# A change to a kernel

A Trainium2 kernel in raw Bass. Each change is traced through the code before it is run; then its result is given, and at the end why.

## The inputs

From the reference program:

~~~python
kernel_name = 'mk_prb_d1_jaxref_r8_a93fec'
_drawn_inputs = setup_inputs
def setup_inputs(seed: int=0):
    np.random.seed(seed)
    _w = jnp.asarray
    def _L0_attn_setup():
        import jax, jax.numpy as jnp
        import numpy as np
        import math
        FEATURE_DIM = 128
        NUM_HEADS = 16
        HEAD_SIZE = FEATURE_DIM // NUM_HEADS
        key = jax.random.key(seed)
        ks = jax.random.split(key, 5)
        B, T, C = (4, 256, FEATURE_DIM)
        scale = 1.0 / math.sqrt(C)
        x = jax.random.normal(ks[0], (B, T, C), dtype=jnp.float32)
        W_qkv = jax.random.uniform(ks[1], (3 * C, C), jnp.float32, -scale, scale)
        b_qkv = jax.random.uniform(ks[2], (3 * C,), jnp.float32, -scale, scale)
        W_out = jax.random.uniform(ks[3], (C, C), jnp.float32, -scale, scale)
        b_out = jax.random.uniform(ks[4], (C,), jnp.float32, -scale, scale)
        return {'x': x, 'W_qkv': W_qkv, 'b_qkv': b_qkv, 'W_out': W_out, 'b_out': b_out}
    _L0_attn_in = _L0_attn_setup()
    def _L0_ffn_setup():
        import jax, jax.numpy as jnp
        import numpy as np
        BLOCK = 16
        _GRID = jnp.array([0.0, 0.5, 1.0, 1.5, 2.0, 3.0, 4.0, 6.0], dtype=jnp.float32)
        _MID = jnp.array([0.25, 0.75, 1.25, 1.75, 2.5, 3.5, 5.0], dtype=jnp.float32)
        def fp4_quant_dequant(x):
            shape = x.shape
            xb = x.reshape(shape[:-1] + (shape[-1] // BLOCK, BLOCK))
            scale = jnp.max(jnp.abs(xb), axis=-1, keepdims=True) / 6.0
            scale = jnp.maximum(scale, jnp.float32(1e-12))
            xn = xb / scale
            idx = jnp.searchsorted(_MID, jnp.abs(xn))
            q = _GRID[idx] * jnp.sign(xn) * scale
            return q.reshape(shape)
        def fp4_linear(x, w):
            xq = fp4_quant_dequant(x)
            wq = fp4_quant_dequant(w)
            return jnp.einsum('bsk,nk->bsn', xq, wq)
        key = jax.random.key(seed)
        k1, k2, k3, k4 = jax.random.split(key, 4)
        H, I = (128, 352)
        x = jax.random.normal(k1, (4, 512, H), dtype=jnp.float32)
        w_gate = jax.random.normal(k2, (I, H), dtype=jnp.float32) * 0.02
        w_up = jax.random.normal(k3, (I, H), dtype=jnp.float32) * 0.02
        w_down = jax.random.normal(k4, (H, I), dtype=jnp.float32) * 0.02
        return {'x': x, 'w_gate': w_gate, 'w_up': w_up, 'w_down': w_down}
    _L0_ffn_in = _L0_ffn_setup()
    _d = {'L0_attn_x': _L0_attn_in['x'], 'L0_attn_W_qkv': _L0_attn_in['W_qkv'], 'L0_attn_b_qkv': _L0_attn_in['b_qkv'], 'L0_attn_W_out': _L0_attn_in['W_out'], 'L0_attn_b_out': _L0_attn_in['b_out'], 'L0_ffn_w_gate': _L0_ffn_in['w_gate'], 'L0_ffn_w_up': _L0_ffn_in['w_up'], 'L0_ffn_w_down': _L0_ffn_in['w_down']}
    _x0 = _d['L0_attn_x']
    _d['L0_attn_x'] = jax.random.normal(jax.random.fold_in(jax.random.key(seed), 1), (4, 1024, 128), dtype=_x0.dtype)
    del _x0
    return _d
def setup_inputs(seed=0):
    import zlib
    import numpy as np
    out = dict(_drawn_inputs(seed))
    spreads = {}
    factors = {'L0_attn_W_qkv': 3.095,
     'L0_ffn_w_gate': 5.652,
     'L0_ffn_w_up': 5.494,
     'L0_ffn_w_down': 5.517,
     'L0_attn_b_qkv': 3.08}
    for name, (base, spread) in spreads.items():
        noise = np.random.default_rng([zlib.crc32(name.encode()), seed]).standard_normal(out[name].shape)
        drawn = base * np.exp(spread * noise) if base else spread * noise
        out[name] = jnp.asarray(drawn.astype(out[name].dtype))
    for name, factor in factors.items():
        out[name] = (out[name] * factor).astype(out[name].dtype)
    return out
~~~

## The kernel

This version passes the check below. Parts that the changes do not touch are left out, as marked.

~~~python
from contextlib import ExitStack
import concourse.bass as bass
from concourse import mybir
F32 = mybir.dt.float32
BF16 = mybir.dt.bfloat16
I32 = mybir.dt.int32
ALU = mybir.AluOpType
ACT = mybir.ActivationFunctionType
AX_X = mybir.AxisListType.X
P = 128
B, T, C = 4, 1024, 128
H, HS = 16, 8
FF = 352
BLOCK = 16
TILES = B * T // P
BT = T // P
CT = 4
CW = CT * P
CHUNKS = TILES // CT
HG = 4
GB = H // HG
GROUPS = B * GB
FT = [(0, 128), (128, 128), (256, 96)]
EPS = 1e-5
SCALE = HS ** -0.5
QPART = [0, 0, 1, 1, 0, 2]
KPART = [0, 1, 0, 1, 2, 0]
NPAIR = len(QPART)
KROWS = NPAIR * HS
MROWS = 3
QROWS = KROWS + 2 * MROWS
HALF_Q = 16
STEPS = 2 * BT
LEAD = 12
PSLOTS = 4
STACK_DMAS = 4
QSTEPS = 9
HSTEPS = 6
def wait(eng, sem, value):
    if not (isinstance(value, int) and value <= 0):
        eng.wait_ge(sem, value)
def build(nc, x, wqkv, bqk_in, bv_in, wout, bout, wgate, wup, wdown, out):
    x_t = x.rearrange("b (n p) c -> p (b n) c", p=P)
    out_t = out.rearrange("b (n p) c -> p (b n) c", p=P)
    stacks_dram = nc.dram_tensor("stacks_dram", (2, 2, 2 * GROUPS, QROWS, 2 * CW), BF16).ap()
    o_dram = nc.dram_tensor("o_dram", (GROUPS, P, T), F32).ap()
    rden_dram = nc.dram_tensor("rden_dram", (GROUPS, HG, T), F32).ap()
    rowmax_dram = nc.dram_tensor("rowmax_dram", (2, MROWS, 32, P), BF16).ap()
    with ExitStack() as ctx:
        def sb(name, shape, dt):
            return ctx.enter_context(nc.sbuf_tensor(name, shape, dt))
        def sem(name):
            return ctx.enter_context(nc.semaphore(name))
        bank = [ctx.enter_context(nc.psum_tensor(f"bank{i}", [P, 512], F32)) for i in range(2)]
        mxbank = [ctx.enter_context(nc.psum_tensor(f"mxbank{i}", [P, 1024], F32)) for i in range(2)]
        obank = [ctx.enter_context(nc.psum_tensor(f"obank{i}", [P, 512], F32)) for i in range(2)]
        ident = sb("ident", [P, P], F32)
        probs = sb("probs", [P, PSLOTS, HG, 512], F32)
        late = sb("late", [P, 2, B, T], F32)
        oT, rdenT = late[:, 0, :, :], late[:, 1, :, :]
        rooms = {"probs": [probs[:, :, :, :].rearrange("p a b t -> p (a b t)"), 0],
                 "late": [late[:, :, :, :].rearrange("p a b t -> p (a b t)"), 0]}
        def carve(of, n, m):
            room = rooms[of]
            at = room[1]
            room[1] += n * m
            assert room[1] <= room[0].shape[1]
            return room[0][:, at:at + n * m].rearrange("p (n m) -> p n m", n=n)
# ... lines 69 to 75 left out
        wqkvT = sb("wqkvT", [P, 3, P], F32)
# ... lines 77 to 80 left out
        WN = 6 * P + FF
# ... lines 82 to 88 left out
        xnT = carve("late", 2, CW)
        xqT = carve("late", 2, CW)
        qk_f = carve("late", 2, CW)
        qk_r = carve("late", 2, CW)
        qk_p = sb("qk_p", [P, 2, 2, 3, CW], BF16)
        silu = carve("probs", CT, FF)
        up = carve("probs", CT, FF)
# ... lines 96 to 103 left out
        kst = sb("kst", [P, 2, 2, 2, 2, 512], BF16)
        minus_ones = sb("minus_ones", [MROWS, 2 * T], BF16)
        v_g = sb("v_g", [P, 2, BT, HG, 32], F32)
# ... lines 107 to 111 left out
        o_e = sb("o_e", [P, 2, 512], F32)
        den = sb("den", [P, 2, HG * T // P], F32)
        rden = sb("rden", [P, 2, HG * T // P], F32)
        res = sb("res", [P, 2, CT, P], F32)
# ... lines 116 to 125 left out
        part1, rem1, part2, part3 = sem("part1"), sem("rem1"), sem("part2"), sem("part3")
        parts_out = [sem(f"parts_out{half}") for half in range(2)]
        gate_up_psum, gate_up_evac, h_ready, hq_ready = sem("gate_up_psum"), sem("gate_up_evac"), sem("h_ready"), sem("hq_ready")
# ... lines 129 to 135 left out
        score_psum, probs_ready, pv_done, o_evac, vg_ready = sem("score_psum"), sem("probs_ready"), sem("pv_done"), sem("o_evac"), sem("vg_ready")
        o_out, den_in, rden_ready, rden_out = sem("o_out"), sem("den_in"), sem("rden_ready"), sem("rden_out")
        oT_in, att_ready, proj_psum = [sem(f"oT_in{b}") for b in range(B)], sem("att_ready"), sem("proj_psum")
        out_ready, out_done = sem("out_ready"), [sem(f"out_done{half}") for half in range(2)]
        def blocks(ap):
            return ap.rearrange("p (n k) -> p n k", k=BLOCK)
        class Steps:
            def __init__(self, dve, base):
                self.dve, self.count = dve, base
            def __call__(self, ins):
                ins.then_inc(quant_step, 1)
                self.count = self.count + 1
                self.dve.wait_ge(quant_step, self.count)
        def block_scales(step, src, n, scales, done):
            am, sc, r0, rs = (scales[:, i, 0:n] for i in range(4))
            step(nc.vector.tensor_reduce(am, blocks(src), AX_X, ALU.max, apply_absolute_value=True))
            step(nc.vector.tensor_scalar(sc, am, 1.0 / 6.0, 1e-12, ALU.mult, ALU.max))
            step(nc.vector.reciprocal(r0, sc))
            last = nc.vector.tensor_scalar(rs, r0, 1.0 - 2.0 ** -23, None, ALU.mult)
            if done is None:
                step(last)
            else:
                last.then_inc(done, 1)
        def times_scale(engine, dst, src, scale, n):
            return engine.tensor_tensor(blocks(dst), blocks(src), scale.unsqueeze(2).to_broadcast([P, n, BLOCK]), ALU.mult)
        def round_scaled(step, a, b, done):
            step(nc.vector.tensor_scalar(b.bitcast(I32), a.bitcast(I32), 0x7F800000, None, ALU.bitwise_and))
            step(nc.vector.tensor_scalar(b, b, 1.0, 1.5 * 2.0 ** 22, ALU.max, ALU.mult))
            step(nc.vector.tensor_tensor(a, a, b, ALU.add))
            last = nc.vector.tensor_tensor(a, a, b, ALU.subtract)
            if done is None:
                step(last)
            else:
                last.then_inc(done, 1)
        def quantise(step, src, dst, n, tmp, scales, done):
            a, b = tmp[:, 0, 0:n * BLOCK], tmp[:, 1, 0:n * BLOCK]
            block_scales(step, src, n, scales, None)
            step(times_scale(nc.vector, a, src, scales[:, 3, 0:n], n))
            round_scaled(step, a, b, None)
            times_scale(nc.vector, dst, a, scales[:, 1, 0:n], n).then_inc(done, 1)
        HB = CT * FF // BLOCK
        def flat_h(half):
            return h[:, half, :, :].rearrange("p n f -> p (n f)")
        block = ctx.enter_context(nc.Block())
        @block.sync
        def _(sp):
            for i in range(4):
                rows = slice(i * TILES // 4, (i + 1) * TILES // 4)
                sp.dma_start(x_all[:, rows, :], x_t[:, rows, :]).then_inc(x_in[i // 2], 16)
            sp.dma_start(wqkvT[:, :, :], wqkv).then_inc(b_in, 16)
            sp.dma_start(woutT[:, :], wout).then_inc(b_in, 16)
            sp.dma_start(bqk[:, :], bqk_in).then_inc(b_in, 16)
# ... lines 188 to 190 left out
            for i, w in enumerate((wgate, wup)):
                for j, (f0, rows) in enumerate(FT):
                    at = (3 * i + j) * P
                    sp.dma_start(w_nat[0:rows, at:at + P], w[f0:f0 + rows, :]).then_inc(w_in, 16)
            sp.dma_start(w_nat[:, 6 * P:WN], wdown).then_inc(w_in, 16)
            sp.wait_ge(init_ok, 1)
            for par in range(2):
                for p in range(2):
                    row = KROWS + MROWS * p
                    sp.dma_start(kst[row:row + MROWS, par, p, :, :, :], minus_ones[:, :]).then_inc(ones_in, 16)
            for half in range(2):
                sp.dma_start(stacks_dram[0, half, 0:2 * GROUPS:2, KROWS:QROWS, :],
                             kst[64:64 + GROUPS * 3, 0, :, half, :, :]).then_inc(zeros_out, 16)
            def store_parts(b, half):
                c = b * 2 + half
                for qk, order in enumerate((QPART, KPART)):
                    sp.wait_ge(part3, c * 2 + qk + 1)
                    for j, part in enumerate(order):
                        dst = stacks_dram[qk, half, bass.ds(b * (2 * GB), 2 * GB), HS * j:HS * (j + 1), :]
                        sp.dma_start(dst, qk_p[:, half, qk, part, :]).then_inc(parts_out[half], 16)
            with sp.Fori(0, B) as b:
                for half in range(2):
# ... lines 213 to 215 left out
            def load_stacks(G, par):
                for p in range(2):
                    sp.dma_start(kst[64 * p:64 * p + KROWS, par, p, :, :, :],
                                 stacks_dram[1, :, G * 2 + p, 0:KROWS, :].rearrange("h r t -> r h t")).then_inc(stacks_in, 16)
                for p, rows in ((0, QROWS), (1, KROWS)):
                    sp.dma_start(qst[64 * p:64 * p + rows, par, :, :, :],
                                 stacks_dram[0, :, G * 2 + p, 0:rows, :].rearrange("h r t -> r h t")).then_inc(stacks_in, 16)
            def max_rows(G, half, par):
                u = G * 2 + half
                sp.wait_ge(mrow_ready, u + 1)
                for j in range(MROWS):
                    dst = rowmax_dram[half, j, :, :].rearrange("n (a t) -> a n t", a=4)
                    sp.dma_start(dst, mrow[:, half, j, :]).then_inc(mrow_out, 16)
                sp.wait_ge(mrow_out, (u + 1) * (MROWS * 16))
                src = rowmax_dram[half, :, 0:HALF_Q, :].rearrange("j (p n) t -> p j (n t)", p=2)
                sp.dma_start(qst[KROWS:QROWS, par, half, :, :], src).then_inc(qrow_in, 16)
            def store_sums(G, half):
                sp.wait_ge(o_evac, G * 2 + half + 1)
                sp.dma_start(o_dram[G, :, half * 512:(half + 1) * 512], o_e[:, half, :]).then_inc(o_out, 16)
            def flat(dram, G):
                return dram[G, :, :].rearrange("h (a t) -> (h a) t", t=HG * T // P)
            def load_dens(G, par):
                wait(sp, o_out, (G + 1) * 32)
                src = o_dram[G, HS:P:32, :].rearrange("h (a t) -> h a t", t=HG * T // P)
                sp.dma_start(den[:, par, :], src).then_inc(den_in, 16)
            def store_rdens(G, par):
                sp.wait_ge(rden_ready, G + 1)
                sp.dma_start(flat(rden_dram, G), rden[:, par, :]).then_inc(rden_out, 16)
            def load_batch(b):
                src = o_dram[b * GB:(b + 1) * GB, :, :].rearrange("g (k r) t -> (g k) r t", r=32)[:, 0:HS, :]
                sp.dma_start(oT[:, b, :], src).then_inc(oT_in[b], 16)
                rd = rden_dram[b * GB:(b + 1) * GB, :, :].rearrange("g h t -> (g h) t")
                sp.dma_start(rdenT[:, b, :], rd.unsqueeze(1).to_broadcast([H, HS, T])).then_inc(oT_in[b], 16)
            def group(G, par, first, last):
                if not last:
                    wait(sp, score_psum, G * (STEPS * HG))
                    load_stacks(G + 1, 1 - par)
                if not first:
                    store_sums(G - 1, 1)
                max_rows(G, 1, par)
                if not first:
                    load_dens(G - 1, 1 - par)
                if last:
                    for b in range(B - 1):
                        load_batch(b)
                store_sums(G, 0)
                if not first:
                    store_rdens(G - 1, 1 - par)
                if not last:
                    max_rows(G + 1, 0, 1 - par)
# ... lines 266 to 275 left out
            store_rdens(GROUPS - 1, 1)
            sp.wait_ge(rden_out, 16 * GROUPS)
            load_batch(B - 1)
        @block.gpsimd
        def _(pool):
            nc.gpsimd.memset(w_nat[:, 0:6 * P], 1.0).then_inc(wpad_ok, 1)
            nc.gpsimd.memset(ident[:, :], 0.0).then_inc(ident_z, 1)
            pool.wait_ge(ident_z, 1)
            nc.gpsimd.affine_select(out=ident[:, :], in_=ident[:, :], compare_op=ALU.not_equal, fill=1.0,
                                    base=0, pattern=[[-1, P]], channel_multiplier=1).then_inc(ident_ok, 1)
# ... lines 286 to 290 left out
            nc.gpsimd.memset(v_all[:, :, :, :, HS:HS + 1], 1.0)
            nc.gpsimd.memset(v_g[:, :, :, :, :], 0.0).then_inc(init_ok, 1)
            def scale_h(c, half):
                pool.wait_ge(h_scales, c + 1)
                times_scale(nc.gpsimd, h_tmp[:, 0, :], flat_h(half), amax_h[:, 3, :], HB).then_inc(h_scaled, 1)
            def restore_h(c, half):
                pool.wait_ge(h_rounded, c + 1)
                times_scale(nc.gpsimd, hq[half][:, :, :].rearrange("p n f -> p (n f)"), h_tmp[:, 0, :],
                            amax_h[:, 1, :], HB).then_inc(hq_ready, 1)
            def add_ffn(c):
                pool.wait_ge(bias_added, c + 1)
                pool.wait_ge(ffn_ready, c + 1)
                xs = x_all[:, bass.ds(c * CT, CT), :]
                nc.gpsimd.tensor_tensor(xs, xs, ffn[:, :].rearrange("p (n c) -> p n c", n=CT),
                                        ALU.add).then_inc(res_ready, 1)
            def chunk(b, half, lag):
                c = b * 2 + half
                if lag == 2:
                    restore_h(c - 2, half)
                pool.wait_ge(xn_ready, c + 1)
                xs = x_all[:, bass.ds(c * CT, CT), :]
                nc.gpsimd.tensor_tensor(xs, xs, bout_b[:, :].unsqueeze(1).to_broadcast([P, CT, P]),
                                        ALU.add).then_inc(bias_added, 1)
                if lag:
                    scale_h(c - 1, 1 - half)
                for qk in range(2):
                    pool.wait_ge(part2, c * 2 + qk + 1)
                    nc.gpsimd.tensor_tensor(qk_p[:, half, qk, 2, :], qk_r[:, qk, :], qk_p[:, half, qk, 1, :],
                                            ALU.subtract).then_inc(part3, 1)
                if lag == 2:
                    add_ffn(c - 2)
                pool.wait_ge(gate_up_evac, (c + 1) * CT)
                nc.gpsimd.tensor_tensor(h[:, half, :, :], silu[:, :, :], up[:, :, :], ALU.mult).then_inc(h_ready, 1)
            pool.wait_ge(b_in, 80)
            chunk(0, 0, 0)
            chunk(0, 1, 1)
            with pool.Fori(1, B) as b:
                chunk(b, 0, 2)
                chunk(b, 1, 2)
            restore_h(CHUNKS - 2, 0)
            scale_h(CHUNKS - 1, 1)
            restore_h(CHUNKS - 1, 1)
            add_ffn(CHUNKS - 2)
            add_ffn(CHUNKS - 1)
            def group_values(G, par):
                wait(pool, pv_done, (G - 1) * STEPS)
                nc.gpsimd.tensor_copy(v_g[:, par, :, :, 0:HS + 1], v_all[:, G, :, :, :]).then_inc(vg_ready, 1)
            def max_parts(G, half):
                u = G * 2 + half
                steps = u * 3
                pool.wait_ge(mxT_ready, u + 1)
                wait(pool, qrow_in, (u - 1) * 16)
                nc.gpsimd.tensor_tensor(mrow[:, half, 0, :], mxT[:, half, :], zero32[:, :], ALU.add).then_inc(max_step, 1)
                pool.wait_ge(max_step, steps + 1)
                nc.gpsimd.tensor_tensor(mrem[:, half, :], mxT[:, half, :], mrow[:, half, 0, :],
                                        ALU.subtract).then_inc(max_step, 1)
                pool.wait_ge(max_step, steps + 2)
                nc.gpsimd.tensor_tensor(mrow[:, half, 1, :], mrem[:, half, :], zero32[:, :], ALU.add).then_inc(max_step, 1)
                pool.wait_ge(max_step, steps + 3)
                nc.gpsimd.tensor_tensor(mrow[:, half, 2, :], mrem[:, half, :], mrow[:, half, 1, :],
                                        ALU.subtract).then_inc(mrow_ready, 1)
            def group(G, par, last):
                if not last:
                    group_values(G + 1, 1 - par)
                max_parts(G, 1)
                if not last:
                    max_parts(G + 1, 0)
            pool.wait_ge(v_ready, CHUNKS * CT)
            group_values(0, 0)
            max_parts(0, 0)
# ... lines 361 to 366 left out
        def _(dve):
# ... lines 368 to 381 left out
            nc.vector.tensor_tensor(dsq, mdif, mdif, ALU.mult)
            nc.vector.tensor_scalar(sv, ssum, 1.0 / C, EPS, ALU.mult, ALU.add).then_inc(stat_step, 1)
            dve.wait_ge(stat_step, 6)
            nc.vector.scalar_tensor_tensor(out=varE[:, :], in0=dsq, scalar=0.25, in1=sv, op0=ALU.mult,
# ... lines 386 to 389 left out
            dve.wait_ge(rstd_step, 2)
            nc.vector.tensor_tensor(r1, r0, r0, ALU.mult).then_inc(rstd_step, 1)
            dve.wait_ge(rstd_step, 3)
            nc.vector.scalar_tensor_tensor(out=r2, in0=r1, scalar=-0.5, in1=varE[:, :], op0=ALU.mult,
                                           op1=ALU.mult).then_inc(rstd_step, 1)
            dve.wait_ge(rstd_step, 4)
            nc.vector.scalar_tensor_tensor(out=r3, in0=r2, scalar=1.5, in1=r0, op0=ALU.add,
                                           op1=ALU.mult).then_inc(rstd_step, 1)
            dve.wait_ge(rstd_step, 5)
            dve.wait_ge(b_in, 80)
            dve.wait_ge(init_ok, 1)
            def steps_before(c):
                return 2 * QSTEPS + (c - 1) * (QSTEPS + HSTEPS)
            def scales_h(c, half, step):
                dve.wait_ge(h_ready, c + 1)
                wait(dve, hq_ready, c)
                block_scales(step, flat_h(half), HB, amax_h, h_scales)
            def round_h(c, step):
                dve.wait_ge(h_scaled, c + 1)
                round_scaled(step, h_tmp[:, 0, :], h_tmp[:, 1, :], h_rounded)
            def chunk(b, half, first=False):
                c = b * 2 + half
                wait(dve, xnT_psum, c - 1)
                for k in range(CT):
                    t = c * CT + k
                    s = nc.vector.tensor_scalar(xn[:, half, k * P:(k + 1) * P], x_all[:, t, :],
                                                mean[:, bass.ds(t, 1)], rstd[:, 3, bass.ds(t, 1)], ALU.subtract, ALU.mult)
                s.then_inc(xn_ready, 1)
                dve.wait_ge(xn_ready, c + 1)
                wait(dve, xqT_psum, c - 1)
                step = Steps(dve, 0 if first else steps_before(c))
                quantise(step, xn[:, half, :], xq[:, half, :], CW // BLOCK, q_tmp, amax, xq_ready)
                if first:
                    dve.wait_ge(w_in, 16 * 7)
                    dve.wait_ge(wpad_ok, 1)
                    quantise(step, w_nat[:, :], w_nat[:, :], WN // BLOCK, h_tmp, amax_h, wq_ready)
                else:
                    scales_h(c - 1, 1 - half, step)
                for qk in range(2):
                    dve.wait_ge(part1, c * 2 + qk + 1)
                    wait(dve, part3, c * 2)
                    nc.vector.tensor_tensor(qk_r[:, qk, :], qk_f[:, qk, :], qk_p[:, half, qk, 0, :],
                                            ALU.subtract).then_inc(rem1, 1)
                dve.wait_ge(v_psum, (c + 1) * CT)
                for k in range(CT):
                    dst = v_all[:, bass.ds(b * GB, GB), half * CT + k, :, 0:HS]
                    src = obank[1][:, k * P:(k + 1) * P]
                    nc.vector.tensor_tensor(dst, src.rearrange("p (g h d) -> p g h d", g=GB, d=HS),
                                            bv_b[:, :].rearrange("p (g h d) -> p g h d", g=GB, d=HS),
                                            ALU.add).then_inc(v_ready, 1)
                if not first:
                    round_h(c - 1, step)
            chunk(0, 0, True)
# ... lines 443 to 449 left out
            def maxima(G, half, lo, hi):
                for n in range(lo, hi):
                    col = (n % 2) * 8 + (n // 2 % 2) * 4 + n // 4
                    dve.wait_ge(max_psum, G * 32 + half * 16 + n + 1)
                    nc.vector.tensor_reduce(mx[:, half, col:col + 1], mxbank[n % 2][:, :], AX_X,
                                            ALU.max).then_inc(max_read, 1)
            def turn_maxima(G, half):
                u = G * 2 + half
                dve.wait_ge(max_read, u * 16 + 16)
                wait(dve, mrow_ready, u - 1)
                nc.vector.transpose(mxT[:, half, :], mx[:, half, :]).then_inc(mxT_ready, 1)
            def reciprocals(G, par):
                dve.wait_ge(den_in, (G + 1) * 16)
                nc.vector.reciprocal(rden[:, par, :], den[:, par, :]).then_inc(rden_ready, 1)
            def group(G, par, first, last):
                maxima(G, 1, 8, 16)
                turn_maxima(G, 1)
                if last:
                    reciprocals(G - 1, 1 - par)
                if not last:
                    maxima(G + 1, 0, 0, 16)
                    if not first:
                        reciprocals(G - 1, 1 - par)
                    turn_maxima(G + 1, 0)
                    maxima(G + 1, 1, 0, 8)
# ... lines 475 to 482 left out
            def batch(b):
                dve.wait_ge(oT_in[b], 32)
                for half in range(2):
                    tok = slice(half * 512, (half + 1) * 512)
                    nc.vector.tensor_tensor(oT[:, b, tok], oT[:, b, tok], rdenT[:, b, tok], ALU.mult).then_inc(att_ready, 1)
                for half in range(2):
                    c = b * 2 + half
                    dve.wait_ge(proj_psum, (c + 1) * CT)
                    wait(dve, out_done[half], b * 16)
                    nc.vector.tensor_tensor(res[:, half, :, :], obank[half][:, :].rearrange("p (n c) -> p n c", n=CT),
                                            x_all[:, c * CT:(c + 1) * CT, :], ALU.add).then_inc(out_ready, 1)
            dve.wait_ge(res_ready, CHUNKS)
            for b in range(B):
                if b == B - 1:
                    reciprocals(GROUPS - 1, 1)
                batch(b)
        @block.scalar
        def _(act):
            act.wait_ge(rstd_step, 1)
            nc.scalar.activation(std[:, :], varE[:, :], ACT.Sqrt).then_inc(std_ready, 1)
            def weights_turned():
                for i in range(9):
                    act.wait_ge(wt_ready, i + 1)
                    rows = P
                    if i < 6:
                        rows = FT[i % 3][1]
                        dst, kp = wguT[:, i // 3, FT[i % 3][0]:FT[i % 3][0] + rows], P
                    else:
                        kp = FT[i - 6][1]
                        dst = wdT[0:kp, i - 6, :]
                    nc.scalar.activation(dst, mxbank[i % 2][0:kp, 0:rows], ACT.Copy).then_inc(wt_copied, 1)
            act.wait_ge(b_in, 80)
            def ffn_out(c):
                for k in range(CT):
                    n = c * CT + k
                    act.wait_ge(hqT_psum, n + 1)
                    if k >= 2:
                        act.wait_ge(down_done, n - 1)
                    src = (bank[1], obank[0])[k % 2]
                    nc.scalar.activation(hqT[:, k % 2, 0:2 * P], src[:, 0:2 * P], ACT.Copy)
                    nc.scalar.activation(hqT[0:96, k % 2, 2 * P:3 * P], src[0:96, 2 * P:3 * P],
                                         ACT.Copy).then_inc(hqT_ready, 1)
                act.wait_ge(down_done, (c + 1) * CT)
                if isinstance(c, int) and c == CHUNKS - 1:
                    act.wait_ge(res_ready, CHUNKS - 1)
                    out_bank = obank[1][:, :]
                else:
                    act.wait_ge(h_ready, c + 2)
                    out_bank = mxbank[0][:, 512:1024]
                nc.scalar.activation(ffn[:, :], out_bank, ACT.Copy).then_inc(ffn_ready, 1)
            def chunk(b, half, first=False, lag=True):
                c = b * 2 + half
                act.wait_ge(xnT_psum, c + 1)
                wait(act, v_psum, (c - 1) * CT)
                nc.scalar.activation(xnT[:, half, :], bank[0][:, :], ACT.Copy).then_inc(xnT_ready, 1)
                for qk in range(2):
                    act.wait_ge(qk_psum, c * 2 + qk + 1)
                    wait(act, rem1, c * 2)
                    nc.scalar.activation(qk_f[:, qk, :], (bank[1], obank[0])[qk][:, :], ACT.Identity,
                                         bias=bqk[:, qk:qk + 1]).then_inc(qk_evac, 1)
                for qk in range(2):
                    act.wait_ge(qk_evac, c * 2 + qk + 1)
                    wait(act, parts_out[half], b * (2 * NPAIR * 16))
                    nc.scalar.activation(qk_p[:, half, qk, 0, :], qk_f[:, qk, :], ACT.Copy).then_inc(part1, 1)
                if first:
                    weights_turned()
                if lag:
                    ffn_out(c - 2)
                act.wait_ge(xqT_psum, c + 1)
                wait(act, gate_up_psum, (c - 1) * CT)
                nc.scalar.activation(xqT[:, half, :], bank[0][:, :], ACT.Copy).then_inc(xqT_ready, 1)
                for k in range(CT):
                    act.wait_ge(gate_up_psum, c * CT + k + 1)
                    wait(act, h_ready, c)
                    nc.scalar.activation(silu[:, k, :], mxbank[k % 2][:, 0:FF], ACT.Silu)
                    nc.scalar.activation(up[:, k, :], mxbank[k % 2][:, 512:512 + FF], ACT.Copy).then_inc(gate_up_evac, 1)
                for qk in range(2):
                    act.wait_ge(rem1, c * 2 + qk + 1)
                    nc.scalar.activation(qk_p[:, half, qk, 1, :], qk_r[:, qk, :], ACT.Copy).then_inc(part2, 1)
            chunk(0, 0, True, False)
            chunk(0, 1, False, False)
            with act.Fori(1, B) as b:
                chunk(b, 0)
                chunk(b, 1)
            ffn_out(CHUNKS - 2)
            ffn_out(CHUNKS - 1)
            def exps(G, s):
                for k in range(HG):
                    n = G * (STEPS * HG) + s * HG + k
                    act.wait_ge(score_psum, n + 1)
                    if k == 0:
                        wait(act, pv_done, G * STEPS + s - PSLOTS + 1)
                    nc.scalar.activation(probs[:, slot(G, s), k, :], bank[k % 2][:, :], ACT.Exp,
                                         scale=SCALE).then_inc(probs_ready, 1)
            def evacuate(G, half):
                act.wait_ge(pv_done, G * STEPS + (half + 1) * BT)
                wait(act, o_out, (G * 2 + half) * 16)
                nc.scalar.activation(o_e[:, half, :], obank[half][:, :], ACT.Copy).then_inc(o_evac, 1)
            def group(G, first, last):
                for s in range(STEPS):
                    exps(G, s)
                    if s == 1 and not first:
                        evacuate(G - 1, 1)
                    if s == BT + 1:
                        evacuate(G, 0)
                if last:
                    evacuate(G, 1)
            group(0, True, False)
            with act.Fori(0, (GROUPS - 2) // 2) as j:
                group(j * 2 + 1, False, False)
                group(j * 2 + 2, False, False)
            group(GROUPS - 1, False, True)
            with act.Fori(0, B) as b:
                for half in range(2):
                    c = b * 2 + half
                    act.wait_ge(out_ready, c + 1)
                    act.dma_start(out_t[:, bass.ds(c * CT, CT), :], res[:, half, :, :]).then_inc(out_done[half], 16)
            for half in range(2):
                act.wait_ge(out_done[half], 16 * B)
        @block.tensor
        def _(pe):
            pe.wait_ge(ident_ok, 1)
            pe.wait_ge(b_in, 80)
            def turn_weights():
                pe.wait_ge(wq_ready, 1)
                for i in range(9):
                    wait(pe, wt_copied, i - 1)
                    if i < 6:
                        rows = FT[i % 3][1]
                        nc.tensor.transpose(mxbank[i % 2][:, 0:rows], w_nat[0:rows, i * P:(i + 1) * P],
                                            ident[0:rows, 0:rows]).then_inc(wt_ready, 1)
                    else:
                        f0, kp = FT[i - 6]
                        nc.tensor.transpose(mxbank[i % 2][0:kp, 0:P], w_nat[:, 6 * P + f0:6 * P + f0 + kp],
                                            ident[:, :]).then_inc(wt_ready, 1)
                pe.wait_ge(wt_copied, 9)
            def ffn_down(c, half):
                def turn(k):
                    if k >= 2:
                        pe.wait_ge(hqT_ready, c * CT + k - 1)
                    for j, (f0, rows) in enumerate(FT):
                        m = nc.tensor.transpose((bank[1], obank[0])[k % 2][0:rows, j * P:(j + 1) * P],
                                                hq[half][:, k, f0:f0 + rows], ident[:, :])
                    m.then_inc(hqT_psum, 1)
                out_bank = mxbank[0][:, 512:1024]
                if isinstance(c, int) and c == CHUNKS - 1:
                    out_bank = obank[1][:, :]
                    pe.wait_ge(v_ready, CHUNKS * CT)
                pe.wait_ge(hq_ready, c + 1)
                turn(0)
                for k in range(CT):
                    if k + 1 < CT:
                        turn(k + 1)
# ... lines 636 to 640 left out
            def chunk(b, half, first=False, lag=True):
                c = b * 2 + half
                pe.wait_ge(xn_ready, c + 1)
                wait(pe, xqT_ready, c)
                for k in range(CT):
                    m = nc.tensor.transpose(bank[0][:, k * P:(k + 1) * P], xn[:, half, k * P:(k + 1) * P], ident[:, :])
                m.then_inc(xnT_psum, 1)
                pe.wait_ge(xnT_ready, c + 1)
                wait(pe, qk_evac, c * 2)
                for qk in range(2):
                    nc.tensor.matmul((bank[1], obank[0])[qk][:, :], wqkvT[:, qk, :], xnT[:, half, :],
                                     start=True, stop=True).then_inc(qk_psum, 1)
                wait(pe, v_ready, c * CT)
                for k in range(CT):
                    nc.tensor.matmul(obank[1][:, k * P:(k + 1) * P], xnT[:, half, k * P:(k + 1) * P],
                                     wqkvT[:, 2, :], start=True, stop=True).then_inc(v_psum, 1)
                if first:
                    turn_weights()
                if lag:
                    pe.wait_ge(qk_evac, c * 2 + 2)
                    ffn_down(c - 2, half)
                pe.wait_ge(xq_ready, c + 1)
                for k in range(CT):
                    m = nc.tensor.transpose(bank[0][:, k * P:(k + 1) * P], xq[:, half, k * P:(k + 1) * P], ident[:, :])
                m.then_inc(xqT_psum, 1)
                pe.wait_ge(xqT_ready, c + 1)
                if lag:
                    pe.wait_ge(ffn_ready, c - 1)
                for k in range(CT):
                    wait(pe, gate_up_evac, c * CT + k - 1)
                    nc.tensor.matmul(mxbank[k % 2][:, 0:FF], xqT[:, half, k * P:(k + 1) * P], wguT[:, 0, 0:FF],
                                     start=True, stop=True)
                    nc.tensor.matmul(mxbank[k % 2][:, 512:512 + FF], xqT[:, half, k * P:(k + 1) * P],
                                     wguT[:, 1, 0:FF], start=True, stop=True).then_inc(gate_up_psum, 1)
            chunk(0, 0, True, False)
            chunk(0, 1, False, False)
            with pe.Fori(1, B) as b:
                chunk(b, 0)
                chunk(b, 1)
            pe.wait_ge(gate_up_evac, CHUNKS * CT)
            ffn_down(CHUNKS - 2, 0)
            pe.wait_ge(ffn_ready, CHUNKS - 1)
            def row_scores(G, par, half, step, parts=range(4)):
                for part in parts:
                    n, s = 2 * step + part // 2, part % 2
                    p, i, t = n % 2, n // 2 % 2, n // 4
                    if s == 0:
                        wait(pe, max_read, G * 32 + half * 16 + n - 1)
                    m = nc.tensor.matmul(mxbank[n % 2][:, s * 512:(s + 1) * 512],
                                         qst[:, par, half, i, t * P:(t + 1) * P],
                                         kst[:, par, p, s, i, :], start=True, stop=True)
                    if s == 1:
                        m.then_inc(max_psum, 1)
            def maxima_step(G, par, s, last, parts):
                if s < STEPS - LEAD:
                    row_scores(G, par, 1, s + LEAD - BT, parts)
                elif not last:
                    if s == STEPS - LEAD and parts[0] == 0:
                        pe.wait_ge(stacks_in, (G + 2) * (16 * STACK_DMAS))
                    k = s - (STEPS - LEAD)
                    row_scores(G + 1, 1 - par, k // BT, k % BT, parts)
            def scores(G, par, s, ks):
                half, st = s // BT, s % BT
                for k in ks:
                    n = G * (STEPS * HG) + s * HG + k
                    wait(pe, probs_ready, n - 1)
                    p, i = k % 2, k // 2
                    nc.tensor.matmul(bank[k % 2][:, :], kst[:, par, p, st // CT, i, st % CT * P:(st % CT + 1) * P],
                                     qst[:, par, half, i, :],
                                     start=True, stop=True).then_inc(score_psum, 1)
            def weigh(G, par, s):
                half, st = s // BT, s % BT
                if s == 0:
                    pe.wait_ge(vg_ready, G + 1)
                if st == 0:
                    wait(pe, o_evac, G * 2 + half - 1)
                pe.wait_ge(probs_ready, G * (STEPS * HG) + (s + 1) * HG)
                for k in range(HG):
                    m = nc.tensor.matmul(obank[half][32 * k:32 * k + 32, :], v_g[:, par, st, k, :],
                                         probs[:, slot(G, s), k, :], start=(st == 0), stop=(st == BT - 1))
                m.then_inc(pv_done, 1)
            def group(G, par, first, last):
                for s in range(STEPS):
                    if s % BT == 0:
                        pe.wait_ge(qrow_in, (G * 2 + s // BT + 1) * 16)
                    for k, parts in enumerate(((0,), (1, 2), (3,), ())):
                        scores(G, par, s, (k,))
                        if parts:
                            maxima_step(G, par, s, last, parts)
                    if s > 0:
                        weigh(G, par, s - 1)
                    elif not first:
                        weigh(G - 1, 1 - par, STEPS - 1)
                if last:
                    weigh(G, par, STEPS - 1)
# ... lines 736 to 738 left out
            for k in range(LEAD):
                if k == LEAD // 2:
                    ffn_down(CHUNKS - 1, 1)
                row_scores(0, 0, k // BT, k % BT)
            pe.wait_ge(ffn_ready, CHUNKS)
            group(0, 0, True, False)
            with pe.Fori(0, (GROUPS - 2) // 2) as j:
                group(j * 2 + 1, 1, False, False)
                group(j * 2 + 2, 0, False, False)
            group(GROUPS - 1, 1, False, True)
            for b in range(B):
                for half in range(2):
                    c = b * 2 + half
                    pe.wait_ge(att_ready, c + 1)
                    if c < 2:
                        pe.wait_ge(o_evac, 2 * GROUPS - 1 + half)
                    else:
                        pe.wait_ge(out_ready, c - 1)
                    for k in range(CT):
                        nc.tensor.matmul(obank[half][:, k * P:(k + 1) * P], oT[:, b, half * 512 + k * P:half * 512 + (k + 1) * P],
                                         woutT[:, :], start=True, stop=True).then_inc(proj_psum, 1)
def slot(G, s):
    return s % 4
def kernel(**inputs):
    import numpy as np
    import concourse.bacc as bacc
# ... lines 765 to 768 left out
    def by_parity(v):
        return v.reshape(GB, 2, 2, HS, -1).transpose(0, 2, 3, 1, 4).reshape(P, -1)
# ... lines 771 to 782 left out
    aps = [nc.dram_tensor(f"in_{n}", v.shape, mybir.dt.from_np(v.dtype), kind="ExternalInput").ap() for n, v in arrays.items()]
    aps.append(nc.dram_tensor("out_y", (B, T, C), F32, kind="ExternalOutput").ap())
# ... lines 785 to 788 left out
~~~

## The check

Each version is built for the chip and then run in the instruction-level simulator with its race detector on. The run must end, and the outputs must be finite and agree with the reference within bounds. A version can fail by a data race, a semaphore race, a deadlock, NaN or inf, wrong values, a read of memory that it has not written, or a refusal by the build. The simulator fills memory that was never written with NaN and refuses most reads of bytes that still belong to an earlier tile. The race detector takes semaphore waits and drains, with what follows from them, as order. Queue order serves between TensorE's matmuls and transposes, except in the row-tile case below; on another engine it does not order a compute instruction's write after an earlier compute instruction's read, whatever the distance. It also counts as data races, when nothing orders them, two engines on one PSUM bank and 32-partition quadrant, reads included; two matmuls from different row tiles of one tiling mode into one bank and quadrant; and two Pool instructions in which different Q7 cores both read or both write the same 16 partitions, the cores being counted from each operand's start partition. A wait on an engine's compute instruction covers its earlier compute instructions. Most reads of SBUF or PSUM bytes last written under another tensor's name are refused, padding included.

## Change 1, to the kernel above

~~~diff
--- before.py
+++ after.py
@@ -51,9 +51,9 @@
             return ctx.enter_context(nc.sbuf_tensor(name, shape, dt))
         def sem(name):
             return ctx.enter_context(nc.semaphore(name))
-        bank = [ctx.enter_context(nc.psum_tensor(f"bank{i}", [P, 512], F32)) for i in range(2)]
+        bank = [ctx.enter_context(nc.psum_tensor(f"bank{i}", [P, 512], F32)) for i in range(3)]
         mxbank = [ctx.enter_context(nc.psum_tensor(f"mxbank{i}", [P, 1024], F32)) for i in range(2)]
-        obank = [ctx.enter_context(nc.psum_tensor(f"obank{i}", [P, 512], F32)) for i in range(2)]
+        obank = ctx.enter_context(nc.psum_tensor("obank", [P, 512], F32))
         ident = sb("ident", [P, P], F32)
         probs = sb("probs", [P, PSLOTS, HG, 512], F32)
         late = sb("late", [P, 2, B, T], F32)
@@ -297,6 +297,9 @@
                 pool.wait_ge(h_rounded, c + 1)
                 times_scale(nc.gpsimd, hq[half][:, :, :].rearrange("p n f -> p (n f)"), h_tmp[:, 0, :],
                             amax_h[:, 1, :], HB).then_inc(hq_ready, 1)
+            def gated(c, half):
+                pool.wait_ge(gate_up_evac, (c + 1) * CT)
+                nc.gpsimd.tensor_tensor(h[:, half, :, :], silu[:, :, :], up[:, :, :], ALU.mult).then_inc(h_ready, 1)
             def add_ffn(c):
                 pool.wait_ge(bias_added, c + 1)
                 pool.wait_ge(ffn_ready, c + 1)
@@ -307,6 +310,8 @@
                 c = b * 2 + half
                 if lag == 2:
                     restore_h(c - 2, half)
+                if lag:
+                    gated(c - 1, 1 - half)
                 pool.wait_ge(xn_ready, c + 1)
                 xs = x_all[:, bass.ds(c * CT, CT), :]
                 nc.gpsimd.tensor_tensor(xs, xs, bout_b[:, :].unsqueeze(1).to_broadcast([P, CT, P]),
@@ -319,8 +324,6 @@
                                             ALU.subtract).then_inc(part3, 1)
                 if lag == 2:
                     add_ffn(c - 2)
-                pool.wait_ge(gate_up_evac, (c + 1) * CT)
-                nc.gpsimd.tensor_tensor(h[:, half, :, :], silu[:, :, :], up[:, :, :], ALU.mult).then_inc(h_ready, 1)
             pool.wait_ge(b_in, 80)
             chunk(0, 0, 0)
             chunk(0, 1, 1)
@@ -328,9 +331,10 @@
                 chunk(b, 0, 2)
                 chunk(b, 1, 2)
             restore_h(CHUNKS - 2, 0)
+            gated(CHUNKS - 1, 1)
             scale_h(CHUNKS - 1, 1)
+            add_ffn(CHUNKS - 2)
             restore_h(CHUNKS - 1, 1)
-            add_ffn(CHUNKS - 2)
             add_ffn(CHUNKS - 1)
             def group_values(G, par):
                 wait(pool, pv_done, (G - 1) * STEPS)
@@ -433,7 +437,7 @@
                 dve.wait_ge(v_psum, (c + 1) * CT)
                 for k in range(CT):
                     dst = v_all[:, bass.ds(b * GB, GB), half * CT + k, :, 0:HS]
-                    src = obank[1][:, k * P:(k + 1) * P]
+                    src = bank[2][:, k * P:(k + 1) * P]
                     nc.vector.tensor_tensor(dst, src.rearrange("p (g h d) -> p g h d", g=GB, d=HS),
                                             bv_b[:, :].rearrange("p (g h d) -> p g h d", g=GB, d=HS),
                                             ALU.add).then_inc(v_ready, 1)
@@ -489,7 +493,7 @@
                     c = b * 2 + half
                     dve.wait_ge(proj_psum, (c + 1) * CT)
                     wait(dve, out_done[half], b * 16)
-                    nc.vector.tensor_tensor(res[:, half, :, :], obank[half][:, :].rearrange("p (n c) -> p n c", n=CT),
+                    nc.vector.tensor_tensor(res[:, half, :, :], (obank, bank[2])[half][:, :].rearrange("p (n c) -> p n c", n=CT),
                                             x_all[:, c * CT:(c + 1) * CT, :], ALU.add).then_inc(out_ready, 1)
             dve.wait_ge(res_ready, CHUNKS)
             for b in range(B):
@@ -518,14 +522,14 @@
                     act.wait_ge(hqT_psum, n + 1)
                     if k >= 2:
                         act.wait_ge(down_done, n - 1)
-                    src = (bank[1], obank[0])[k % 2]
+                    src = (bank[1], obank)[k % 2]
                     nc.scalar.activation(hqT[:, k % 2, 0:2 * P], src[:, 0:2 * P], ACT.Copy)
                     nc.scalar.activation(hqT[0:96, k % 2, 2 * P:3 * P], src[0:96, 2 * P:3 * P],
                                          ACT.Copy).then_inc(hqT_ready, 1)
                 act.wait_ge(down_done, (c + 1) * CT)
                 if isinstance(c, int) and c == CHUNKS - 1:
                     act.wait_ge(res_ready, CHUNKS - 1)
-                    out_bank = obank[1][:, :]
+                    out_bank = bank[2][:, :]
                 else:
                     act.wait_ge(h_ready, c + 2)
                     out_bank = mxbank[0][:, 512:1024]
@@ -538,7 +542,7 @@
                 for qk in range(2):
                     act.wait_ge(qk_psum, c * 2 + qk + 1)
                     wait(act, rem1, c * 2)
-                    nc.scalar.activation(qk_f[:, qk, :], (bank[1], obank[0])[qk][:, :], ACT.Identity,
+                    nc.scalar.activation(qk_f[:, qk, :], (bank[1], obank)[qk][:, :], ACT.Identity,
                                          bias=bqk[:, qk:qk + 1]).then_inc(qk_evac, 1)
                 for qk in range(2):
                     act.wait_ge(qk_evac, c * 2 + qk + 1)
@@ -556,9 +560,9 @@
                     wait(act, h_ready, c)
                     nc.scalar.activation(silu[:, k, :], mxbank[k % 2][:, 0:FF], ACT.Silu)
                     nc.scalar.activation(up[:, k, :], mxbank[k % 2][:, 512:512 + FF], ACT.Copy).then_inc(gate_up_evac, 1)
-                for qk in range(2):
-                    act.wait_ge(rem1, c * 2 + qk + 1)
-                    nc.scalar.activation(qk_p[:, half, qk, 1, :], qk_r[:, qk, :], ACT.Copy).then_inc(part2, 1)
+                    if k < 2:
+                        act.wait_ge(rem1, c * 2 + k + 1)
+                        nc.scalar.activation(qk_p[:, half, k, 1, :], qk_r[:, k, :], ACT.Copy).then_inc(part2, 1)
             chunk(0, 0, True, False)
             chunk(0, 1, False, False)
             with act.Fori(1, B) as b:
@@ -572,18 +576,18 @@
                     act.wait_ge(score_psum, n + 1)
                     if k == 0:
                         wait(act, pv_done, G * STEPS + s - PSLOTS + 1)
-                    nc.scalar.activation(probs[:, slot(G, s), k, :], bank[k % 2][:, :], ACT.Exp,
+                    nc.scalar.activation(probs[:, slot(G, s), k, :], bank[k % 3][:, :], ACT.Exp,
                                          scale=SCALE).then_inc(probs_ready, 1)
             def evacuate(G, half):
                 act.wait_ge(pv_done, G * STEPS + (half + 1) * BT)
                 wait(act, o_out, (G * 2 + half) * 16)
-                nc.scalar.activation(o_e[:, half, :], obank[half][:, :], ACT.Copy).then_inc(o_evac, 1)
+                nc.scalar.activation(o_e[:, half, :], obank[:, :], ACT.Copy).then_inc(o_evac, 1)
             def group(G, first, last):
                 for s in range(STEPS):
                     exps(G, s)
-                    if s == 1 and not first:
+                    if s == 0 and not first:
                         evacuate(G - 1, 1)
-                    if s == BT + 1:
+                    if s == BT:
                         evacuate(G, 0)
                 if last:
                     evacuate(G, 1)
@@ -621,12 +625,12 @@
                     if k >= 2:
                         pe.wait_ge(hqT_ready, c * CT + k - 1)
                     for j, (f0, rows) in enumerate(FT):
-                        m = nc.tensor.transpose((bank[1], obank[0])[k % 2][0:rows, j * P:(j + 1) * P],
+                        m = nc.tensor.transpose((bank[1], obank)[k % 2][0:rows, j * P:(j + 1) * P],
                                                 hq[half][:, k, f0:f0 + rows], ident[:, :])
                     m.then_inc(hqT_psum, 1)
                 out_bank = mxbank[0][:, 512:1024]
                 if isinstance(c, int) and c == CHUNKS - 1:
-                    out_bank = obank[1][:, :]
+                    out_bank = bank[2][:, :]
                     pe.wait_ge(v_ready, CHUNKS * CT)
                 pe.wait_ge(hq_ready, c + 1)
                 turn(0)
@@ -648,11 +652,11 @@
                 pe.wait_ge(xnT_ready, c + 1)
                 wait(pe, qk_evac, c * 2)
                 for qk in range(2):
-                    nc.tensor.matmul((bank[1], obank[0])[qk][:, :], wqkvT[:, qk, :], xnT[:, half, :],
+                    nc.tensor.matmul((bank[1], obank)[qk][:, :], wqkvT[:, qk, :], xnT[:, half, :],
                                      start=True, stop=True).then_inc(qk_psum, 1)
                 wait(pe, v_ready, c * CT)
                 for k in range(CT):
-                    nc.tensor.matmul(obank[1][:, k * P:(k + 1) * P], xnT[:, half, k * P:(k + 1) * P],
+                    nc.tensor.matmul(bank[2][:, k * P:(k + 1) * P], xnT[:, half, k * P:(k + 1) * P],
                                      wqkvT[:, 2, :], start=True, stop=True).then_inc(v_psum, 1)
                 if first:
                     turn_weights()
@@ -703,9 +707,9 @@
                 half, st = s // BT, s % BT
                 for k in ks:
                     n = G * (STEPS * HG) + s * HG + k
-                    wait(pe, probs_ready, n - 1)
+                    wait(pe, probs_ready, (n, n - 3, n - 3, n - 2)[k])
                     p, i = k % 2, k // 2
-                    nc.tensor.matmul(bank[k % 2][:, :], kst[:, par, p, st // CT, i, st % CT * P:(st % CT + 1) * P],
+                    nc.tensor.matmul(bank[k % 3][:, :], kst[:, par, p, st // CT, i, st % CT * P:(st % CT + 1) * P],
                                      qst[:, par, half, i, :],
                                      start=True, stop=True).then_inc(score_psum, 1)
             def weigh(G, par, s):
@@ -713,20 +717,19 @@
                 if s == 0:
                     pe.wait_ge(vg_ready, G + 1)
                 if st == 0:
-                    wait(pe, o_evac, G * 2 + half - 1)
+                    wait(pe, o_evac, G * 2 + half)
                 pe.wait_ge(probs_ready, G * (STEPS * HG) + (s + 1) * HG)
                 for k in range(HG):
-                    m = nc.tensor.matmul(obank[half][32 * k:32 * k + 32, :], v_g[:, par, st, k, :],
+                    m = nc.tensor.matmul(obank[32 * k:32 * k + 32, :], v_g[:, par, st, k, :],
                                          probs[:, slot(G, s), k, :], start=(st == 0), stop=(st == BT - 1))
                 m.then_inc(pv_done, 1)
             def group(G, par, first, last):
                 for s in range(STEPS):
                     if s % BT == 0:
                         pe.wait_ge(qrow_in, (G * 2 + s // BT + 1) * 16)
-                    for k, parts in enumerate(((0,), (1, 2), (3,), ())):
+                    for k in range(HG):
+                        maxima_step(G, par, s, last, (k,))
                         scores(G, par, s, (k,))
-                        if parts:
-                            maxima_step(G, par, s, last, parts)
                     if s > 0:
                         weigh(G, par, s - 1)
                     elif not first:
@@ -751,11 +754,11 @@
                     c = b * 2 + half
                     pe.wait_ge(att_ready, c + 1)
                     if c < 2:
-                        pe.wait_ge(o_evac, 2 * GROUPS - 1 + half)
+                        pe.wait_ge(o_evac, 2 * GROUPS)
                     else:
                         pe.wait_ge(out_ready, c - 1)
                     for k in range(CT):
-                        nc.tensor.matmul(obank[half][:, k * P:(k + 1) * P], oT[:, b, half * 512 + k * P:half * 512 + (k + 1) * P],
+                        nc.tensor.matmul((obank, bank[2])[half][:, k * P:(k + 1) * P], oT[:, b, half * 512 + k * P:half * 512 + (k + 1) * P],
                                          woutT[:, :], start=True, stop=True).then_inc(proj_psum, 1)
 def slot(G, s):
     return s % 4
~~~

### Trace

1. The hunks, in order:
 - PSUM: `bank` 2 to 3 tensors, `obank` 2 to 1.
 - Pool: new `gated`. `chunk` calls `gated(c - 1, 1 - half)` after `restore_h(c - 2, half)`, and the old multiply at the end goes. In the tail `gated(CHUNKS - 1, 1)` is added and `add_ffn(CHUNKS - 2)` goes before `restore_h(CHUNKS - 1, 1)`.
 - DVE: V values from `bank[2]`; output sums from `(obank, bank[2])[half]`.
 - Act: renames; `part2` copies move into the gate/up loop; exps read `bank[k % 3]`; `evacuate` reads the one `obank`, after s == 0 and s == BT.
 - PE: renames; score waits `(n, n - 3, n - 3, n - 2)[k]`; `weigh` waits `o_evac` at `G * 2 + half`; `maxima_step` before each score; projection waits `o_evac, 2 * GROUPS`.

2. PSUM space. Three `bank` of 2 KiB, two `mxbank` of 4 KiB and one `obank` of 2 KiB make 6 + 8 + 2 = 16 KiB, exactly the eight banks. Every tensor is whole banks.

3. Does moving the multiply lose an order that `hq_ready` used to carry? Before, `restore_h(c-2)` followed chunk c-1's multiply, so `hq_ready` implied `gate_up_evac >= 4c`. Now it runs ahead of `gated(c-1)`. `ffn_down(c-2)` writes `mxbank[0][:, 512:1024]`, which Act reads for chunk c-1 at k = 0 and 2. PE chunk c first does `pe.wait_ge(xnT_ready, c + 1)`, and that Act copy follows all gate/up copies of chunk c-1 on Act. A wait on an engine's compute instruction covers its earlier compute instructions, so the order survives. Lines inside `ffn_down` are left out, but this does not need them. At the tail, `pe.wait_ge(gate_up_evac, CHUNKS * CT)` does it.

4. Other users of that order.
 - `ffn`: Act's `ffn_out(c)` overwrites it after `h_ready >= c + 2`, that is `gated(c+1)`, now in Pool chunk c+2. Its last reader is `add_ffn(c-1)`, at the end of Pool chunk c+1, still earlier. For c = 6, `gated(7)` follows `add_ffn(5)`; for c = 7, the wait is `res_ready` 7, `add_ffn(6)`.
 - `h[1-half]`: `gated(c-1)` overwrites chunk c-3, read by Pool `scale_h(c-3)` and DVE. `restore_h(c-2)` just before waits `h_rounded >= c-1`, whose `round_h(c-2)` waited `h_scaled >= c-1`. Both reads are covered.
 - `hq[half]`: `restore_h(c-2)` overwrites what `ffn_down(c-4)` read. `h_rounded` c-1 comes after DVE's `v_psum >= 4c` wait in chunk c-1, and those PE matmuls follow chunk c-2's `ffn_down`.
 - `silu` and `up`: Act waits `h_ready >= c`, the multiply of c-1.
 - `h_tmp` and `amax_h`: DVE's `hq_ready >= c-1` wait still precedes reuse.

5. Can the new Pool place deadlock? Chunk 1: `gated(0, 0)` needs `gate_up_evac` 4 from Act chunk 0. Act chunk 0 now waits `rem1` 1 and 2 inside the loop; DVE gives these after the weight quantise and `part1`, with no need of gate matmuls. Chunk c: Act needs `rem1` 2c+1, DVE needs `scales_h(c-1)`, which needs `h_ready` c, from `gated(c-1)`, needing only Act chunk c-1. `ffn_out(c-2)` needs `h_ready` c, likewise issued at the start of Pool chunk c. No edge returns. Tail: `add_ffn(6)` waits `ffn_ready` 7, which needs `hq_ready` 7 and `h_ready` 8, both already issued by Pool. `restore_h(7)` comes next and `ffn_down(7)` gets 8.

6. `part2` early: `qk_p[:, half, k, 1, :]` is written after the `parts_out` wait higher in the chunk, and `qk_r` after `rem1`. `part2` counts still run 2c+1, 2c+2. Pool waits these as before.

7. Score banks. k = 0,1,2,3 uses banks 0,1,2,0. At n = 4, bank 0 was last read by exp 3, and the wait is `probs_ready` 4. At n = 5, bank 1 by exp 1: wait 2. At n = 6, bank 2 by exp 2: wait 3. At n = 7, bank 0 by exp 4: wait 5. At n = 3: wait 1, exp 0. At n = 0 to 2 nothing is waited, but `pe.wait_ge(ffn_ready, CHUNKS)` before `group(0...)` covers Act's last reads of `bank[0]`, `bank[1]`, `bank[2]` and `obank`. DVE's V reads of `bank[2]` end at `v_ready` 32, waited in `ffn_down(7)`.

8. One `obank`. Unit u = 2G + half starts after `o_evac >= u`, so units 0 to u-1 are evacuated. Is there a cycle? Group G, s = 0: PE issues four scores and then `weigh(G-1, 15)`; Act does `exps(G, 0)`, then waits `pv_done` 16G, which that weigh supplies. PE step 1 needs at n = 4 the exps of step 0, already ahead of the evacuation, and at its k = 3 an exp just after it. Then `weigh(G, 0)` finds `o_evac` 2G. At s = 8 the same holds: `pv_done` 16G+8 comes from `weigh(G, 7)` in PE step 8, and `weigh(G, 8)` in step 9 finds 2G+1. The last group evacuates after `weigh(15, 15)`.
 Each head's 32-partition output has its own quadrant, and by the Trainium skill a first matmul's clear covers just the quadrants it writes, so four open groups in one bank keep their sums.

9. Sync's side. `evacuate(G-1, 1)` waits for `store_sums(G-1, 0)`, issued before `max_rows(G, 0)`, which PE needs to begin group G. `evacuate(G, 0)` waits for `store_sums(G-1, 1)`, ahead of `max_rows(G, 1)`, needed by PE step 8. Neither waits forward. Store u is not issued before `o_evac` u+1, so `o_out` has no surplus increments at Act's wait.

10. `maxima_step` before scores. Parts 0 to 3 still run in order, so `s == 0` waits and `max_psum` counts hold. At s = 4 the stacks wait precedes that step's scores; sync's load waits only `score_psum` 64G, reached in group G-1. In steps 0 to 3, `row_scores(G, par, 1, ...)` precedes `max_rows(G, 1)`, which depends on all its maxima. The scores of a step do not wait for DVE's maxima of the same step. No cycle.

11. Projection: c = 0 and 1 wait `o_evac` 32. That Act instruction follows every exp, so `bank[2]` and `obank` are free. Its supply needs `store_sums(15, 0)` only, before `store_rdens(14)` on sync, with `reciprocals(14)` done in DVE's last group. For c >= 2, `out_ready` c-1 covers DVE's read of the same bank, and PE and DVE pick the same bank by half.

12. Weighing. The riskiest new access is `ffn_down` writing `mxbank[0]` once `hq_ready` no longer implies evacuation; `pe.wait_ge(xnT_ready, c + 1)` closes it. The single `obank` is closed by `wait(pe, o_evac, G * 2 + half)`. No fault was found, so the forecast is a pass; what remains is the unseen lines.

Verdict before the run: it passes the check (chance of passing: 88 in 100).

### Result

The version passed the check.

## Why change 1 passed

A near version failed with a data race:

~~~text
PsumBankConflict: PSUM bank conflict (core 0): Activation READ(obank) and the earlier PE WRITE(obank) both use PSUM bank 7, partitions 0-31, and nothing orders them: the earlier instruction is PE instruction #3453 and engine Activation is only synchronized with PE instructions through #3449.
Prior Instruction I-5360 :  PE Matmult out=[dt.float32@obank_set+384:[[512, 128], [1, 128]]] in=[dt.float32@woutT_set:[[128, 128], [1, 128]], dt.float32@late_set+384:[[8192, 128], [1, 128]]] start_tensor_calc=True stop_tensor_calc=True tile_size=(128, 128) tile_position=(0, 0)  update:S[proj_psum]++1
[cut]
~~~

From that version to this one:

~~~diff
--- before.py
+++ after.py
@@ -755,5 +755,5 @@
                     pe.wait_ge(att_ready, c + 1)
                     if c < 2:
-                        pe.wait_ge(o_evac, 2 * GROUPS - 1 + half)
+                        pe.wait_ge(o_evac, 2 * GROUPS)
                     else:
                         pe.wait_ge(out_ready, c - 1)
~~~

The place where the near version breaks is the handover of the single `obank` from the attention sums to the output projection. With GROUPS = 16 there are 32 units, and every one is evacuated from the same tensor. The line that holds it is `pe.wait_ge(o_evac, 2 * GROUPS)`, a wait for 32, which is met only after `evacuate(15, 1)` has finished reading.

The near version waited `2 * GROUPS - 1 + half`, which is 31 for c = 0. That is met after unit 30, so the first projection could write `obank` while unit 31 was still to be read. The message names a PE write with `woutT` at `obank` +384 and `late` +384, which is c = 0, k = 3. Activation is synchronized only through PE #3449. The write is #3453, the fourth of the four projection matmuls if they are numbered consecutively. The Activation read is not printed in full; it is likely the copy in `evacuate(15, 1)`, whose `pv_done` wait is 256.

In the kernel before the change, 31 was enough: unit 30 used `obank[0]` and unit 31 used `obank[1]`, and c = 1 waited 32.

The rule that decides the case comes from the message and the stated check: two engines on one PSUM bank and quadrant need an order. The Trainium skill calls such a collision a hardware error. The near version on a chip: not run.

The trace in hindsight. The forecast was right. Step 11 decided it, with "c = 0 and 1 wait `o_evac` 32", though it stressed the exps rather than unit 31's own read of `obank`.

Step 5 is false in "needing only Act chunk c-1": from chunk 2 on, `restore_h(c - 2, half)` stands ahead on Pool and waits `h_rounded` c-1, from DVE's chunk c-1. That adds no cycle.

Step 11 is false in "needs `store_sums(15, 0)` only": `evacuate(15, 1)` also waits `pv_done` 256, as step 8 allows.

Step 12 ranked the `mxbank[0]` write as riskiest; the near run shows the projection wait was a real risk too. The pass settles the doubt about the unseen `ffn_down` lines for the simulator only.

To carry over. When two alternating PSUM banks are merged into one, recount every semaphore threshold that guarded one of the pair, including the wait at the hand-over to the next phase, because the last unit now lives in the same bank.
